# A change to a kernel

A Trainium2 kernel in Tile for eight cores. Each change is traced through the code before it is run; then its result is given, and at the end why.

## The inputs

From the reference program:

~~~python
kernel_name = 'mk_macaron_d1_jaxref_r8_867f2d'
_drawn_inputs = setup_float32
def setup_float32(seed: int=0):
    np.random.seed(seed)
    _w = jnp.asarray
    def _L0_attn_setup():
        import jax, jax.numpy as jnp
        import numpy as np
        B, L, D = (2, 256, 128)
        H, HD = (16, 64)
        LD = 32
        key = jax.random.key(0)
        ks = jax.random.split(key, 6)
        s = lambda fan_in: 1.0 / np.sqrt(fan_in)
        x_bld = jax.random.normal(ks[0], (B, L, D), dtype=jnp.float32)
        Wq = jax.random.normal(ks[1], (D, H, HD), dtype=jnp.float32) * s(D)
        Wkv_down = jax.random.normal(ks[2], (D, LD), dtype=jnp.float32) * s(D)
        Wk_up = jax.random.normal(ks[3], (LD, H, HD), dtype=jnp.float32) * s(LD)
        Wv_up = jax.random.normal(ks[4], (LD, H, HD), dtype=jnp.float32) * s(LD)
        Wout = jax.random.normal(ks[5], (H, HD, D), dtype=jnp.float32) * s(H * HD)
        return {'x_bld': x_bld, 'Wq': Wq, 'Wkv_down': Wkv_down, 'Wk_up': Wk_up, 'Wv_up': Wv_up, 'Wout': Wout}
    _L0_attn_in = _L0_attn_setup()
    def _L0_ffn_setup():
        import jax, jax.numpy as jnp
        import numpy as np
        INT4_QMAX = 7.0
        def simulate_quantize_int4(w):
            scale = jnp.max(jnp.abs(w)) / INT4_QMAX
            q = jnp.clip(jnp.round(w / scale), -8.0, 7.0)
            return q * scale
        key = jax.random.key(0)
        k_x, k_w, k_bias, k_a, k_b = jax.random.split(key, 5)
        d_in, features, rank = (128, 128, 16)
        x = jax.random.normal(k_x, (4, 1024, d_in), dtype=jnp.float32)
        kernel = jax.random.normal(k_w, (d_in, features), dtype=jnp.float32)
        bias = jax.random.normal(k_bias, (features,), dtype=jnp.float32)
        a = jax.random.normal(k_a, (d_in, rank), dtype=jnp.float32) * (1.0 / np.sqrt(d_in))
        b = jax.random.normal(k_b, (rank, features), dtype=jnp.float32) * 0.01
        return {'x': x, 'kernel': kernel, 'bias': bias, 'a': a, 'b': b}
    _L0_ffn_in = _L0_ffn_setup()
    _d = {'L0_attn_x_bld': _L0_attn_in['x_bld'], 'L0_attn_Wq': _L0_attn_in['Wq'], 'L0_attn_Wkv_down': _L0_attn_in['Wkv_down'], 'L0_attn_Wk_up': _L0_attn_in['Wk_up'], 'L0_attn_Wv_up': _L0_attn_in['Wv_up'], 'L0_attn_Wout': _L0_attn_in['Wout'], 'L0_ffn_kernel': _L0_ffn_in['kernel'], 'L0_ffn_bias': _L0_ffn_in['bias'], 'L0_ffn_a': _L0_ffn_in['a'], 'L0_ffn_b': _L0_ffn_in['b']}
    _x0 = _d['L0_attn_x_bld']
    _d['L0_attn_x_bld'] = jax.random.normal(jax.random.fold_in(jax.random.key(0), 1), (16, 512, 128), dtype=_x0.dtype)
    del _x0
    return _d
def setup_float32(seed=0):
    import zlib
    import numpy as np
    out = dict(_drawn_inputs(seed))
    spreads = {}
    factors = {'L0_ffn_a': 8.0, 'L0_ffn_b': 8.0}
    for name, (base, spread) in spreads.items():
        noise = np.random.default_rng([zlib.crc32(name.encode()), seed]).standard_normal(out[name].shape)
        drawn = base * np.exp(spread * noise) if base else spread * noise
        out[name] = jnp.asarray(drawn.astype(out[name].dtype))
    for name, factor in factors.items():
        out[name] = (out[name] * factor).astype(out[name].dtype)
    return out
def setup_inputs():
    return {k: jnp.asarray(v).astype(jnp.bfloat16) for k, v in setup_float32(0).items()}
~~~

## The kernel

This version passes the check below.

~~~python
import concourse.bass as bass
from concourse import mybir
from concourse.libnrt import PhysicalAddress, get_dma_mask_from_physical, logical_to_physical_core_id
BF = mybir.dt.bfloat16
F32 = mybir.dt.float32
ALU = mybir.AluOpType
ACTF = mybir.ActivationFunctionType
AX = mybir.AxisListType
NT = 8
MAGIC = 12582912.0
R7 = 0.14285714924335479736328125
def input_shard_spec():
    return {"L0_attn_x_bld": (("core_a", "core_b", "hbm"), None, None)}
def kernel(tc, ins, outs):
    nc = tc.nc
    out = outs[0]
    x = ins["L0_attn_x_bld"]
    Wq, Wkv = ins["L0_attn_Wq"], ins["L0_attn_Wkv_down"]
    Wk, Wv, Wo = ins["L0_attn_Wk_up"], ins["L0_attn_Wv_up"], ins["L0_attn_Wout"]
    kern, bias, la, lb = ins["L0_ffn_kernel"], ins["L0_ffn_bias"], ins["L0_ffn_a"], ins["L0_ffn_b"]
    V, S, G, PE = nc.vector, nc.scalar, nc.gpsimd, nc.tensor
    with tc.sbuf_pool(name="cst", bufs=1) as cst, \
         tc.sbuf_pool(name="wk", bufs=2) as wk, \
         tc.sbuf_pool(name="pp", bufs=6) as pp, \
         tc.psum_pool(name="ps", bufs=2) as ps, \
         tc.psum_pool(name="py", bufs=2) as py, \
         tc.psum_pool(name="pm", bufs=2) as pm:
        def m_tile(shape, dt, name):
            return pm.tile(shape, dt, name=name, tag="m")
        x_sb = cst.tile([128, NT, 128], BF, name="x_sb")
        xv = x.rearrange("b (t p) d -> p (b t) d", p=128)
        kern_sb = cst.tile([128, 128], BF, name="kern_sb")
        wq_sb = cst.tile([128, 8, 128], BF, name="wq_sb")
        wk_sb = cst.tile([32, 8, 128], BF, name="wk_sb")
        a_sb = cst.tile([128, 16], BF, name="a_sb")
        b_sb = cst.tile([16, 128], BF, name="b_sb")
        wkv_sb = cst.tile([128, 32], BF, name="wkv_sb")
        bias_bc = cst.tile([128, 128], BF, name="bias_bc")
        wv_sb = cst.tile([32, 8, 128], BF, name="wv_sb")
        wo_sb = cst.tile([128, 8, 128], BF, name="wo_sb")
        nc.sync.dma_start(out=kern_sb[:], in_=kern[:, :])
        S.dma_start(out=x_sb[:, 0:4, :], in_=xv[:, 0:4, :])
        nc.sync.dma_start(out=a_sb[:], in_=la[:, :])
        S.dma_start(out=wk_sb[:], in_=Wk.rearrange("c (p two) k -> c p (two k)", two=2))
        S.preload_act_table_set("natural_log_exp_and_others")
        nc.sync.dma_start(out=b_sb[:], in_=lb[:, :])
        nc.sync.dma_start(out=wq_sb[:], in_=Wq.rearrange("d (p two) k -> d p (two k)", two=2))
        nc.sync.dma_start(out=wkv_sb[:], in_=Wkv[:, :])
        nc.sync.dma_start(out=bias_bc[:], in_=bias.rearrange("(o f) -> o f", o=1).to_broadcast((128, 128)))
        nc.sync.dma_start(out=x_sb[:, 4:8, :], in_=xv[:, 4:8, :])
        nc.sync.dma_start(out=wv_sb[:], in_=Wv.rearrange("c (p two) k -> c p (two k)", two=2))
        nc.sync.dma_start(out=wo_sb[:], in_=Wo.rearrange("(p two) k o -> (two k) p o", two=2))
        ones = cst.tile([128, 128], BF, name="ones")
        ident = cst.tile([128, 128], BF, name="ident")
        cen = cst.tile([128, 128], BF, name="cen")
        wkT = cst.tile([128, 8, 2, 32], BF, name="wkT")
        wkvZ = cst.tile([128, 640], BF, name="wkvZ")
        eps = cst.tile([128, 1], F32, name="eps")
        mhalf = cst.tile([128, 4], F32, name="mhalf")
        v1 = cst.tile([128, NT, 33], BF, name="v1")
        wvT = cst.tile([128, 8, 128], BF, name="wvT")
        recv = cst.tile([128, 8, NT, 128], BF, name="recv")
        V.memset(ones[:], 1.0)
        G.memset(cen[:], -1.0 / 128)
        G.affine_select(out=ident[:], in_=ones[:], pattern=[[-1, 128]], base=0, channel_multiplier=1,
                        compare_op=ALU.is_equal, fill=0.0)
        G.affine_select(out=cen[:], in_=cen[:], pattern=[[-1, 128]], base=0, channel_multiplier=1,
                        compare_op=ALU.not_equal, fill=127.0 / 128)
        V.memset(wkT[:], 0.0)
        V.memset(wkvZ[:], 0.0)
        V.memset(eps[:], 1e-5)
        V.memset(v1[:], 1.0)
        V.memset(mhalf[:], -0.5)
        V.memset(wvT[:], 0.0)
        G.memset(recv[:, :, 6:8, :], 0.0)
        x1 = cst.tile([128, NT, 128], BF, name="x1")
        xpb = cst.tile([128, NT, 128], F32, name="xpb")
        x1nT = cst.tile([128, NT, 128], BF, name="x1nT")
        xT = cst.tile([128, NT, 128], BF, name="xT")
        latZ = cst.tile([128, NT, 4, 128], BF, name="latZ")
        qT = cst.tile([128, 2, 4, 512], BF, name="qT")
        r_all = cst.tile([128, NT, 16], F32, name="r_all")
        weff = cst.tile([128, 128], BF, name="weff")
        wc = cst.tile([128, 128], BF, name="wc")
        hb = cst.tile([128, 128], BF, name="hb")
        wqk = cst.tile([128, 4, 128], BF, name="wqk")
        wvo = cst.tile([128, 4, 128], BF, name="wvo")
        osb = cst.tile([128, NT, 128], BF, name="osb")
        def weights_quant():
            small = lambda n: cst.tile([128, 1], F32, name=n)
            amax = cst.tile([128, 1], BF, name="amax")
            V.tensor_reduce(out=amax[:], in_=kern_sb[:], axis=AX.X, op=ALU.max, apply_absolute_value=True)
            pa = m_tile([1, 128], BF, "pa")
            PE.transpose(pa[:], amax[:], ident[:])
            gmax = cst.tile([1, 1], BF, name="gmax")
            V.tensor_reduce(out=gmax[:], in_=pa[:], axis=AX.X, op=ALU.max)
            pg = m_tile([128, 1], F32, "pg")
            PE.matmul(pg[:], ones[0:1, :], gmax[:], start=True, stop=True)
            yield
            rg, gm, s0, e0, e1, scale = small("rg"), small("gm"), small("s0"), small("e0"), small("e1"), small("scale")
            rinv, d0, d1, nd, hs = small("rinv"), small("d0"), small("d1"), small("nd"), small("hs")
            q0 = cst.tile([128, 128], F32, name="q0")
            q1 = cst.tile([128, 128], F32, name="q1")
            V.tensor_copy(gm[:], pg[:])
            V.reciprocal(rg[:], pg[:])
            V.tensor_scalar(out=s0[:], in0=gm[:], scalar1=R7, scalar2=None, op0=ALU.mult)
            V.tensor_scalar(out=rinv[:], in0=rg[:], scalar1=7.0, scalar2=None, op0=ALU.mult)
            V.scalar_tensor_tensor(out=e0[:], in0=s0[:], scalar=-8.0, in1=gm[:], op0=ALU.mult, op1=ALU.add)
            V.tensor_scalar(out=q0[:], in0=kern_sb[:], scalar1=rinv[:], scalar2=384.0, op0=ALU.mult, op1=ALU.add)
            V.tensor_tensor(out=e1[:], in0=e0[:], in1=s0[:], op=ALU.add)
            V.tensor_scalar(out=q0[:], in0=q0[:], scalar1=-384.0, scalar2=None, op0=ALU.add)
            V.scalar_tensor_tensor(out=scale[:], in0=e1[:], scalar=R7, in1=s0[:], op0=ALU.mult, op1=ALU.add)
            V.scalar_tensor_tensor(out=d0[:], in0=scale[:], scalar=-8.0, in1=gm[:], op0=ALU.mult, op1=ALU.add)
            V.tensor_scalar(out=hs[:], in0=scale[:], scalar1=0.5, scalar2=None, op0=ALU.mult)
            V.tensor_tensor(out=d1[:], in0=d0[:], in1=scale[:], op=ALU.add)
            V.tensor_tensor(out=nd[:], in0=d1[:], in1=rg[:], op=ALU.mult)
            V.scalar_tensor_tensor(out=q1[:], in0=q0[:], scalar=nd[:], in1=q0[:], op0=ALU.mult, op1=ALU.add)
            V.tensor_scalar(out=q1[:], in0=q1[:], scalar1=MAGIC, scalar2=-MAGIC, op0=ALU.add, op1=ALU.add)
            V.tensor_scalar(out=q1[:], in0=q1[:], scalar1=-8.0, scalar2=7.0, op0=ALU.max, op1=ALU.min)
            yield
            pat = m_tile([16, 128], BF, "pat")
            PE.transpose(pat[:], a_sb[:], ident[:])
            aT = cst.tile([16, 128], BF, name="aT")
            S.mul(aT[:], pat[:], 0.5)
            pab = m_tile([128, 128], F32, "pab")
            PE.matmul(pab[:], aT[:], b_sb[:], start=True, stop=True)
            V.scalar_tensor_tensor(out=weff[:], in0=q1[:], scalar=hs[:], in1=pab[:], op0=ALU.mult, op1=ALU.add)
            yield
            pc = m_tile([128, 128], F32, "pc")
            PE.matmul(pc[:], cen[:], weff[:], start=True, stop=True)
            S.copy(wc[:], pc[:])
            yield
        def weights_qk():
            wqT = cst.tile([128, 8, 128], BF, name="wqT")
            pk = m_tile([128, 8, 32], BF, "pk")
            for i in range(8):
                PE.transpose(pk[:, i, :], wk_sb[:, i, :], ident[0:32, 0:32])
            S.copy(wkT[0:64, :, 0, :], pk[0:64, :, :])
            S.copy(wkT[64:128, :, 1, :], pk[64:128, :, :])
            yield
            for half in range(2):
                pt = m_tile([128, 4, 128], BF, "pt")
                for i in range(4):
                    PE.transpose(pt[:, i, :], wq_sb[:, half * 4 + i, :], ident[:])
                S.copy(wqT[:, half * 4:half * 4 + 4, :], pt[:])
                yield
            pw = m_tile([128, 8, 64], F32, "pw")
            for i in range(8):
                PE.matmul(pw[:, i, :], wqT[:, i, :], wkT[:, i, :, :], start=(i == 0), stop=(i == 7), skip_group_check=True)
            S.copy(wqk[:], pw[:].rearrange("p (g i) c -> p g (i c)", g=4))
            V.tensor_copy(wkvZ[:].rearrange("p (r z) -> p r z", z=160)[:, :, 0:32],
                          wkv_sb[:].unsqueeze(1).to_broadcast((128, 4, 32)))
            yield
        def weights_vo():
            pv = m_tile([128, 8, 32], BF, "pv")
            for i in range(8):
                PE.transpose(pv[:, i, :], wv_sb[:, i, :], ident[0:32, 0:32])
            for par in range(2):
                for hh in range(2):
                    V.tensor_copy(
                        wvT[hh * 64:hh * 64 + 64, par::2, par * 64 + hh * 32:par * 64 + hh * 32 + 32],
                        pv[hh * 64:hh * 64 + 64, par::2, :])
            yield
            po = m_tile([128, 4, 128], F32, "po")
            for i in range(8):
                PE.matmul(po[:, i // 2, :], wvT[:, i, :], wo_sb[:, i, :], start=(i == 0), stop=(i == 7),
                          skip_group_check=True)
            V.tensor_copy(wvo[:], po[:])
            yield
        def stats(src, n, fast):
            st = wk.tile([128, 4, 6], F32, name="st")
            mv = wk.tile([128, 4, 2], F32, name="mv")
            rs = wk.tile([128, 4], F32, name="rs")
            for i in range(n):
                V.bn_stats(out=st[:, i, :], in_=src[:, i, :])
            for i in range(n):
                V.bn_aggr(out=mv[:, i, :], in_=st[:, i, :])
            ve = wk.tile([128, 4], F32, name="ve")
            if fast:
                S.activation(ve[:, 0:n], mv[:, 0:n, 1], ACTF.Ln, bias=eps[:])
                S.activation(rs[:, 0:n], ve[:, 0:n], ACTF.Exp, scale=-0.5)
            else:
                G.tensor_scalar(out=ve[:, 0:n], in0=mv[:, 0:n, 1], scalar1=1e-5, scalar2=None, op0=ALU.add)
                G.tensor_tensor(out=rs[:, 0:n], in0=ve[:, 0:n], in1=mhalf[:, 0:n], op=ALU.pow)
            return mv, rs
        def norm(src, mv, rs, i, dst):
            V.tensor_scalar(out=dst, in0=src, scalar1=mv[:, i, 0:1], scalar2=rs[:, i:i + 1],
                            op0=ALU.subtract, op1=ALU.mult)
        rs1 = {}
        def raw(t0, n, on_act):
            cp = S.copy if on_act else V.tensor_copy
            mv, rs = stats(x_sb[:, t0:t0 + n, :], n, on_act)
            for i in range(n):
                rs1[t0 + i] = rs[:, i:i + 1]
            pt = m_tile([128, n, 128], BF, "ptx")
            for i in range(n):
                PE.transpose(pt[:, i, :], x_sb[:, t0 + i, :], ident[:])
            cp(xT[:, t0:t0 + n, :], pt[:])
            yield
        def bias_add(t0, n):
            G.tensor_tensor(out=xpb[:, t0:t0 + n, :], in0=x_sb[:, t0:t0 + n, :],
                            in1=hb[:].unsqueeze(1).to_broadcast((128, n, 128)), op=ALU.add)
        def front(t, on_act, act_rs):
            b, c0 = t // 4, (t % 4) * 128
            cp = S.copy if on_act else V.tensor_copy
            pf = m_tile([128, 128], F32, "pf")
            PE.matmul(pf[:], xT[:, t, :], wc[:], start=True, stop=True)
            V.scalar_tensor_tensor(out=x1[:, t, :], in0=pf[:], scalar=rs1[t], in1=xpb[:, t, :], op0=ALU.mult, op1=ALU.add)
            xn2 = wk.tile([128, 128], BF, name="xn2")
            mv, rs = stats(x1[:, t:t + 1, :], 1, act_rs)
            norm(x1[:, t, :], mv, rs, 0, xn2[:])
            yield
            pt2 = m_tile([128, 128], BF, "pt2")
            PE.transpose(pt2[:], xn2[:], ident[:])
            cp(x1nT[:, t, :], pt2[:])
            yield
            pl = m_tile([128, 4, 128], F32, "pl")
            for j in range(4):
                PE.matmul(pl[:, j, :], wkvZ[:, j * 128:j * 128 + 128], x1nT[:, t, :], start=(j == 0), stop=(j == 3),
                          skip_group_check=True)
            cp(latZ[:, t, :, :], pl[:])
            pq = m_tile([128, 4, 128], F32, "pq")
            for g in range(4):
                PE.matmul(pq[:, g, :], wqk[:, g, :], x1nT[:, t, :], start=(g == 0), stop=(g == 3), skip_group_check=True)
            V.tensor_copy(qT[:, b, :, c0:c0 + 128], pq[:])
            yield
            pvv = m_tile([128, 32], F32, "pvv")
            PE.matmul(pvv[:], x1nT[:, t, :], wkv_sb[:], start=True, stop=True)
            V.tensor_copy(v1[:, t, 0:32], pvv[:])
            yield
        def tail(t, yn, last):
            pt = m_tile([128, 4, 128], BF, "pty")
            for g in range(4):
                PE.transpose(pt[:, g, :], yn[:, g, :, :].rearrange("p a c -> p (a c)"), ident[:])
            ynT = wk.tile([128, 4, 128], BF, name="ynT")
            V.tensor_copy(ynT[:], pt[:])
            yield
            po = m_tile([128, 128], F32, "pox")
            for g in range(4):
                PE.matmul(po[:], ynT[:, g, :], wvo[:, g, :], start=(g == 0), stop=(g == 3))
            x2 = wk.tile([128, 1, 128], BF, name="x2")
            V.tensor_tensor(out=x2[:, 0, :], in0=po[:], in1=x1[:, t, :], op=ALU.add)
            yield
            x2b = wk.tile([128, 128], F32, name="x2b")
            pt3 = m_tile([128, 128], BF, "pt3")
            PE.transpose(pt3[:], x2[:, 0, :], ident[:])
            xT3 = wk.tile([128, 128], BF, name="xT3")
            mv, rs = stats(x2, 1, last)
            (S.copy if last else V.tensor_copy)(xT3[:], pt3[:])
            (V if last else G).tensor_tensor(out=x2b[:], in0=x2[:, 0, :], in1=hb[:], op=ALU.add)
            yield
            pf = m_tile([128, 128], F32, "pf3")
            PE.matmul(pf[:], xT3[:], wc[:], start=True, stop=True)
            V.scalar_tensor_tensor(out=osb[:, t, :], in0=pf[:], scalar=rs[:, 0:1], in1=x2b[:], op0=ALU.mult, op1=ALU.add)
            yield
        chunks = []
        for t in range(NT):
            for jp in range(2):
                kbs = [t % 4] + list(range(t % 4))
                for i, kb in enumerate(kbs):
                    chunks.append((t // 4, t % 4, jp, kb, i == 0, i == len(kbs) - 1))
        state = {}
        def emit_S(c):
            b, qt, jp, kb, first, last = c
            s = ps.tile([128, 2, 4, 128], F32, name="s")
            for jj in range(2):
                PE.matmul(s[:, jj, :, :], latZ[:, b * 4 + kb, jp * 2 + jj, :],
                          qT[:, b, :, qt * 128:qt * 128 + 128], start=True, stop=True)
            p = pp.tile([128, 2, 4, 128], BF, name="p")
            S.activation(p[:], s[:], ACTF.Exp, scale=0.125)
            if kb == qt:
                G.affine_select(out=p[:], in_=p[:], pattern=[[0, 8], [1, 128]], base=0, channel_multiplier=-1,
                                compare_op=ALU.is_ge, fill=0.0)
            return p
        def emit_AV(c, p):
            b, qt, jp, kb, first, last = c
            t = b * 4 + qt
            if first:
                state["y", t, jp] = py.tile([128, 4, 2, 33], F32, name="y")
                if jp == 0:
                    state["yn", t] = wk.tile([128, 4, 4, 32], BF, name="yn")
            y, yn = state["y", t, jp], state["yn", t]
            for g in range(4):
                for jj in range(2):
                    PE.matmul(y[:, g, jj, :], p[:, jj, g, :], v1[:, b * 4 + kb, :],
                              start=first and g == 0 and jj == 0, stop=last and g == 3 and jj == 1,
                              skip_group_check=True)
            if last:
                rr = r_all[:, t, jp * 8:jp * 8 + 8].rearrange("p (g j) -> p g j", g=4)
                V.reciprocal(rr, y[:, :, :, 32])
                V.tensor_tensor(out=yn[:, :, jp * 2:jp * 2 + 2, :], in0=y[:, :, :, 0:32],
                                in1=rr.unsqueeze(3).to_broadcast((128, 4, 2, 32)), op=ALU.mult)
                if jp == 1:
                    tails.append((t, tail(t, yn, t == NT - 1)))
        fronts, tails = [], []
        def step(q):
            while q:
                if next(q[0][1], 0) == 0:
                    t = q.pop(0)[0]
                    if q is tails:
                        finished(t)
                    continue
                return True
            return False
        def need(t):
            while any(tt == t for tt, _ in fronts):
                step(fronts)
        ov = out.rearrange("(r b) (t p) d -> p r (b t) d", r=8, p=128)
        def broadcast(i, t0, n):
            inc = cc.remote_dma_broadcast_einops(recv[:, :, t0:t0 + n, :], osb[:, t0:t0 + n, :],
                                                 remote_sem=cc.sems[i], repeat="R p t c -> S p R t c")
            cc.wait_inc(cc.sems[i], inc, acquire=[recv[:, :, t0:t0 + n, :]])
            for r in range(8):
                nc.sync.dma_start(out=ov[:, r, t0:t0 + n, :], in_=recv[:, r, t0:t0 + n, :])
        def finished(t):
            if t == 3:
                broadcast(0, 0, 4)
            if t == 5:
                broadcast(1, 4, 2)
        with tc.collective(replica_groups=[list(range(8))], shared_outs=[recv[:]], sems=4) as cc:
            S.mul(hb[:], bias_bc[:], 0.5)
            bias_add(0, 1)
            bias_add(1, 3)
            wq_g, qk_g, f0 = weights_quant(), weights_qk(), front(0, True, True)
            next(wq_g)
            for _ in raw(0, 4, True):
                pass
            next(wq_g)
            next(qk_g)
            next(wq_g)
            next(qk_g), next(qk_g)
            next(wq_g)
            for _ in range(3):
                next(f0, 0), next(qk_g, 0)
            for _ in f0:
                pass
            f1 = front(1, True, True)
            for _ in f1:
                pass
            fronts.append((-1, weights_vo()))
            fronts.append((2, front(2, False, False)))
            fronts.append((3, front(3, False, False)))
            bias_add(4, 4)
            fronts.append((-1, raw(4, 4, False)))
            for t in range(4, NT):
                fronts.append((t, front(t, False, False)))
            pend = []
            LAG = 2
            for i, c in enumerate(chunks):
                need(c[0] * 4 + c[1])
                p = emit_S(c)
                pend.append((c, p))
                if len(pend) > LAG:
                    emit_AV(*pend.pop(0))
                step(tails)
                step(fronts)
            while pend:
                emit_AV(*pend.pop(0))
                step(tails)
            while tails:
                step(tails)
            for arm in tc.SwitchCoreId([mybir.EngineType.Pool], n=128):
                rank = arm.logical % 8
                root = logical_to_physical_core_id(arm.logical - rank, trn_type="TRN2")
                me = arm.pa.phys
                for i, t in enumerate((6, 7)):
                    if rank:
                        pa = PhysicalAddress.from_phys(root)
                        cc.remote_dma(recv[:, rank, t, :], osb[:, t, :], remote_sem=cc.sems[2 + i], pid=pa.pnc,
                                      routing_id=pa.rid, dma_engine_mask=get_dma_mask_from_physical(me, root))
                    else:
                        total = sum(bin(get_dma_mask_from_physical(
                            logical_to_physical_core_id(arm.logical + r, trn_type="TRN2"), me)).count("1")
                            for r in range(1, 8))
                        G.tensor_copy(recv[:, 0, t, :], osb[:, t, :])
                        cc.wait_inc(cc.sems[2 + i], total, acquire=[recv[:, :, t, :]])
            for t in (6, 7):
                for r in range(0, 8, 2):
                    (nc.sync if r % 4 else S).dma_start(out=ov[:, r:r + 2, t, :], in_=recv[:, r:r + 2, t, :])
~~~

## The check

Each version is built for the chip and then run in the instruction-level simulator with its race detector on. The run must end, and the outputs must be finite and agree with the reference within bounds. A version can fail by a data race, a semaphore race, a deadlock, NaN or inf, wrong values, a read of memory that it has not written, or a refusal by the build. The simulator fills memory that was never written with NaN and refuses most reads of bytes that still belong to an earlier tile. Tile gives a tile its slot at its first write; tiles of one tag take their slots in the order in which the code first writes them, while other ready work may be reordered; a deadlock over slots is found when the kernel is built.

## Change 1, to the kernel above

~~~diff
--- before.py
+++ after.py
@@ -73,11 +73,16 @@
         V.memset(mhalf[:], -0.5)
         V.memset(wvT[:], 0.0)
         G.memset(recv[:, :, 6:8, :], 0.0)
+        warm = cst.tile([128, 512], BF, name="warm")
+        V.memset(warm[:], 0.0)
         x1 = cst.tile([128, NT, 128], BF, name="x1")
         xpb = cst.tile([128, NT, 128], F32, name="xpb")
         x1nT = cst.tile([128, NT, 128], BF, name="x1nT")
         xT = cst.tile([128, NT, 128], BF, name="xT")
         latZ = cst.tile([128, NT, 4, 128], BF, name="latZ")
+        lat4 = cst.tile([128, 4, 128], BF, name="lat4")
+        wkv4 = cst.tile([128, 4, 32], BF, name="wkv4")
+        V.memset(latZ[:, 4:8, :, :], 0.0)
         qT = cst.tile([128, 2, 4, 512], BF, name="qT")
         r_all = cst.tile([128, NT, 16], F32, name="r_all")
         weff = cst.tile([128, 128], BF, name="weff")
@@ -86,71 +91,59 @@
         wqk = cst.tile([128, 4, 128], BF, name="wqk")
         wvo = cst.tile([128, 4, 128], BF, name="wvo")
         osb = cst.tile([128, NT, 128], BF, name="osb")
-        def weights_quant():
-            small = lambda n: cst.tile([128, 1], F32, name=n)
-            amax = cst.tile([128, 1], BF, name="amax")
-            V.tensor_reduce(out=amax[:], in_=kern_sb[:], axis=AX.X, op=ALU.max, apply_absolute_value=True)
-            pa = m_tile([1, 128], BF, "pa")
-            PE.transpose(pa[:], amax[:], ident[:])
-            gmax = cst.tile([1, 1], BF, name="gmax")
-            V.tensor_reduce(out=gmax[:], in_=pa[:], axis=AX.X, op=ALU.max)
-            pg = m_tile([128, 1], F32, "pg")
-            PE.matmul(pg[:], ones[0:1, :], gmax[:], start=True, stop=True)
-            yield
-            rg, gm, s0, e0, e1, scale = small("rg"), small("gm"), small("s0"), small("e0"), small("e1"), small("scale")
-            rinv, d0, d1, nd, hs = small("rinv"), small("d0"), small("d1"), small("nd"), small("hs")
-            q0 = cst.tile([128, 128], F32, name="q0")
-            q1 = cst.tile([128, 128], F32, name="q1")
-            V.tensor_copy(gm[:], pg[:])
-            V.reciprocal(rg[:], pg[:])
-            V.tensor_scalar(out=s0[:], in0=gm[:], scalar1=R7, scalar2=None, op0=ALU.mult)
-            V.tensor_scalar(out=rinv[:], in0=rg[:], scalar1=7.0, scalar2=None, op0=ALU.mult)
-            V.scalar_tensor_tensor(out=e0[:], in0=s0[:], scalar=-8.0, in1=gm[:], op0=ALU.mult, op1=ALU.add)
-            V.tensor_scalar(out=q0[:], in0=kern_sb[:], scalar1=rinv[:], scalar2=384.0, op0=ALU.mult, op1=ALU.add)
-            V.tensor_tensor(out=e1[:], in0=e0[:], in1=s0[:], op=ALU.add)
-            V.tensor_scalar(out=q0[:], in0=q0[:], scalar1=-384.0, scalar2=None, op0=ALU.add)
-            V.scalar_tensor_tensor(out=scale[:], in0=e1[:], scalar=R7, in1=s0[:], op0=ALU.mult, op1=ALU.add)
-            V.scalar_tensor_tensor(out=d0[:], in0=scale[:], scalar=-8.0, in1=gm[:], op0=ALU.mult, op1=ALU.add)
-            V.tensor_scalar(out=hs[:], in0=scale[:], scalar1=0.5, scalar2=None, op0=ALU.mult)
-            V.tensor_tensor(out=d1[:], in0=d0[:], in1=scale[:], op=ALU.add)
-            V.tensor_tensor(out=nd[:], in0=d1[:], in1=rg[:], op=ALU.mult)
-            V.scalar_tensor_tensor(out=q1[:], in0=q0[:], scalar=nd[:], in1=q0[:], op0=ALU.mult, op1=ALU.add)
-            V.tensor_scalar(out=q1[:], in0=q1[:], scalar1=MAGIC, scalar2=-MAGIC, op0=ALU.add, op1=ALU.add)
-            V.tensor_scalar(out=q1[:], in0=q1[:], scalar1=-8.0, scalar2=7.0, op0=ALU.max, op1=ALU.min)
-            yield
-            pat = m_tile([16, 128], BF, "pat")
-            PE.transpose(pat[:], a_sb[:], ident[:])
-            aT = cst.tile([16, 128], BF, name="aT")
-            S.mul(aT[:], pat[:], 0.5)
-            pab = m_tile([128, 128], F32, "pab")
-            PE.matmul(pab[:], aT[:], b_sb[:], start=True, stop=True)
-            V.scalar_tensor_tensor(out=weff[:], in0=q1[:], scalar=hs[:], in1=pab[:], op0=ALU.mult, op1=ALU.add)
-            yield
-            pc = m_tile([128, 128], F32, "pc")
-            PE.matmul(pc[:], cen[:], weff[:], start=True, stop=True)
-            S.copy(wc[:], pc[:])
-            yield
-        def weights_qk():
-            wqT = cst.tile([128, 8, 128], BF, name="wqT")
-            pk = m_tile([128, 8, 32], BF, "pk")
-            for i in range(8):
-                PE.transpose(pk[:, i, :], wk_sb[:, i, :], ident[0:32, 0:32])
-            S.copy(wkT[0:64, :, 0, :], pk[0:64, :, :])
-            S.copy(wkT[64:128, :, 1, :], pk[64:128, :, :])
-            yield
-            for half in range(2):
-                pt = m_tile([128, 4, 128], BF, "pt")
-                for i in range(4):
-                    PE.transpose(pt[:, i, :], wq_sb[:, half * 4 + i, :], ident[:])
-                S.copy(wqT[:, half * 4:half * 4 + 4, :], pt[:])
-                yield
-            pw = m_tile([128, 8, 64], F32, "pw")
-            for i in range(8):
-                PE.matmul(pw[:, i, :], wqT[:, i, :], wkT[:, i, :, :], start=(i == 0), stop=(i == 7), skip_group_check=True)
-            S.copy(wqk[:], pw[:].rearrange("p (g i) c -> p g (i c)", g=4))
-            V.tensor_copy(wkvZ[:].rearrange("p (r z) -> p r z", z=160)[:, :, 0:32],
-                          wkv_sb[:].unsqueeze(1).to_broadcast((128, 4, 32)))
-            yield
+        def small(n):
+            return cst.tile([128, 1], F32, name=n)
+        def warm_up(n):
+            for _ in range(n):
+                pz = ps.tile([128, 2, 4, 128], F32, name="s")
+                PE.matmul(pz[:, 0, :, :], ident[:], warm[:], start=True, stop=True)
+        def stats(src, n, mv):
+            st = wk.tile([128, 4, 6], F32, name="st")
+            for i in range(n):
+                V.bn_stats(out=st[:, i, :], in_=src[:, i, :])
+            for i in range(n):
+                V.bn_aggr(out=mv[:, i, :], in_=st[:, i, :])
+        def rstd(mv, n, on_act):
+            ve = wk.tile([128, 4], F32, name="ve")
+            rs = wk.tile([128, 4], F32, name="rs")
+            if on_act:
+                S.activation(ve[:, 0:n], mv[:, 0:n, 1], ACTF.Ln, bias=eps[:])
+                S.activation(rs[:, 0:n], ve[:, 0:n], ACTF.Exp, scale=-0.5)
+            else:
+                G.tensor_scalar(out=ve[:, 0:n], in0=mv[:, 0:n, 1], scalar1=1e-5, scalar2=None, op0=ALU.add)
+                G.tensor_tensor(out=rs[:, 0:n], in0=ve[:, 0:n], in1=mhalf[:, 0:n], op=ALU.pow)
+            return rs
+        def new_mv():
+            return wk.tile([128, 4, 2], F32, name="mv")
+        def norm(src, mv, rs, i, dst):
+            V.tensor_scalar(out=dst, in0=src, scalar1=mv[:, i, 0:1], scalar2=rs[:, i:i + 1],
+                            op0=ALU.subtract, op1=ALU.mult)
+        def ffn_psum(t, w, xt):
+            pf = m_tile([128, 128], F32, "pf")
+            PE.matmul(pf[:], xt, w[:], start=True, stop=True)
+            return pf
+        def put_x1(t, pf, rs):
+            V.scalar_tensor_tensor(out=x1[:, t, :], in0=pf[:], scalar=rs, in1=xpb[:, t, :], op0=ALU.mult, op1=ALU.add)
+        def q_psum(t):
+            pq = m_tile([128, 4, 128], F32, "pq")
+            for g in range(4):
+                PE.matmul(pq[:, g, :], wqk[:, g, :], x1nT[:, t, :], start=(g == 0), stop=(g == 3), skip_group_check=True)
+            return pq
+        def lat_psum(t):
+            pl = m_tile([128, 4, 128], F32, "pl")
+            for j in range(4):
+                PE.matmul(pl[:, j, :], wkvZ[:, j * 128:j * 128 + 128], x1nT[:, t, :], start=(j == 0), stop=(j == 3),
+                          skip_group_check=True)
+            return pl
+        def v_proj(t):
+            pvv = m_tile([128, 32], F32, "pvv")
+            PE.matmul(pvv[:], x1nT[:, t, :], wkv_sb[:], start=True, stop=True)
+            V.tensor_copy(v1[:, t, 0:32], pvv[:])
+        def q_cols(t):
+            return qT[:, t // 4, :, (t % 4) * 128:(t % 4) * 128 + 128]
+        def bias_add(t0, n):
+            G.tensor_tensor(out=xpb[:, t0:t0 + n, :], in0=x_sb[:, t0:t0 + n, :],
+                            in1=hb[:].unsqueeze(1).to_broadcast((128, n, 128)), op=ALU.add)
         def weights_vo():
             pv = m_tile([128, 8, 32], BF, "pv")
             for i in range(8):
@@ -167,66 +160,53 @@
                           skip_group_check=True)
             V.tensor_copy(wvo[:], po[:])
             yield
-        def stats(src, n, fast):
-            st = wk.tile([128, 4, 6], F32, name="st")
-            mv = wk.tile([128, 4, 2], F32, name="mv")
-            rs = wk.tile([128, 4], F32, name="rs")
-            for i in range(n):
-                V.bn_stats(out=st[:, i, :], in_=src[:, i, :])
-            for i in range(n):
-                V.bn_aggr(out=mv[:, i, :], in_=st[:, i, :])
-            ve = wk.tile([128, 4], F32, name="ve")
-            if fast:
-                S.activation(ve[:, 0:n], mv[:, 0:n, 1], ACTF.Ln, bias=eps[:])
-                S.activation(rs[:, 0:n], ve[:, 0:n], ACTF.Exp, scale=-0.5)
-            else:
-                G.tensor_scalar(out=ve[:, 0:n], in0=mv[:, 0:n, 1], scalar1=1e-5, scalar2=None, op0=ALU.add)
-                G.tensor_tensor(out=rs[:, 0:n], in0=ve[:, 0:n], in1=mhalf[:, 0:n], op=ALU.pow)
-            return mv, rs
-        def norm(src, mv, rs, i, dst):
-            V.tensor_scalar(out=dst, in0=src, scalar1=mv[:, i, 0:1], scalar2=rs[:, i:i + 1],
-                            op0=ALU.subtract, op1=ALU.mult)
-        rs1 = {}
-        def raw(t0, n, on_act):
-            cp = S.copy if on_act else V.tensor_copy
-            mv, rs = stats(x_sb[:, t0:t0 + n, :], n, on_act)
-            for i in range(n):
-                rs1[t0 + i] = rs[:, i:i + 1]
-            pt = m_tile([128, n, 128], BF, "ptx")
-            for i in range(n):
-                PE.transpose(pt[:, i, :], x_sb[:, t0 + i, :], ident[:])
-            cp(xT[:, t0:t0 + n, :], pt[:])
-            yield
-        def bias_add(t0, n):
-            G.tensor_tensor(out=xpb[:, t0:t0 + n, :], in0=x_sb[:, t0:t0 + n, :],
-                            in1=hb[:].unsqueeze(1).to_broadcast((128, n, 128)), op=ALU.add)
-        def front(t, on_act, act_rs):
-            b, c0 = t // 4, (t % 4) * 128
-            cp = S.copy if on_act else V.tensor_copy
-            pf = m_tile([128, 128], F32, "pf")
-            PE.matmul(pf[:], xT[:, t, :], wc[:], start=True, stop=True)
-            V.scalar_tensor_tensor(out=x1[:, t, :], in0=pf[:], scalar=rs1[t], in1=xpb[:, t, :], op0=ALU.mult, op1=ALU.add)
-            xn2 = wk.tile([128, 128], BF, name="xn2")
-            mv, rs = stats(x1[:, t:t + 1, :], 1, act_rs)
-            norm(x1[:, t, :], mv, rs, 0, xn2[:])
-            yield
-            pt2 = m_tile([128, 128], BF, "pt2")
-            PE.transpose(pt2[:], xn2[:], ident[:])
-            cp(x1nT[:, t, :], pt2[:])
-            yield
-            pl = m_tile([128, 4, 128], F32, "pl")
+        def raw4():
+            mv = new_mv()
+            stats(x_sb[:, 4:8, :], 4, mv)
+            state["rs4"] = rstd(mv, 4, False)
+            pt = m_tile([128, 4, 128], BF, "ptx")
+            for i in range(4):
+                PE.transpose(pt[:, i, :], x_sb[:, 4 + i, :], ident[:])
+            V.tensor_copy(xT[:, 4:8, :], pt[:])
+            yield
+        def front1():
+            rs = state["rs4"]
+            mvs = []
+            for t in range(4, 8):
+                put_x1(t, ffn_psum(t, wc, xT[:, t, :]), rs[:, t - 4:t - 3])
+                yield
+            for t0 in (4, 6):
+                mv = new_mv()
+                stats(x1[:, t0:t0 + 2, :], 2, mv)
+                mvs.append((mv, rstd(mv, 2, False)))
+                yield
+            xn2 = wk.tile([128, 4, 128], BF, name="xn4")
+            for t in range(4, 8):
+                mv, rs2 = mvs[(t - 4) // 2]
+                norm(x1[:, t, :], mv, rs2, (t - 4) % 2, xn2[:, t - 4, :])
+                if t % 2:
+                    yield
+            pt2 = m_tile([128, 4, 128], BF, "pt2")
+            for i in range(4):
+                PE.transpose(pt2[:, i, :], xn2[:, i, :], ident[:])
+            V.tensor_copy(x1nT[:, 4:8, :], pt2[:])
+            yield
+            xf = x1nT[:, 4:8, :].rearrange("p t c -> p (t c)")
+            pl = m_tile([128, 512], F32, "pl4")
+            PE.matmul(pl[:], wkv4[:].rearrange("p r c -> p (r c)"), xf, start=True, stop=True)
+            V.tensor_copy(lat4[:], pl[:].rearrange("p (t c) -> p t c", t=4))
             for j in range(4):
-                PE.matmul(pl[:, j, :], wkvZ[:, j * 128:j * 128 + 128], x1nT[:, t, :], start=(j == 0), stop=(j == 3),
-                          skip_group_check=True)
-            cp(latZ[:, t, :, :], pl[:])
-            pq = m_tile([128, 4, 128], F32, "pq")
+                nc.sync.dma_start(out=latZ[32 * j:32 * j + 32, 4:8, j, :], in_=lat4[32 * j:32 * j + 32, :, :])
+            yield
             for g in range(4):
-                PE.matmul(pq[:, g, :], wqk[:, g, :], x1nT[:, t, :], start=(g == 0), stop=(g == 3), skip_group_check=True)
-            V.tensor_copy(qT[:, b, :, c0:c0 + 128], pq[:])
-            yield
-            pvv = m_tile([128, 32], F32, "pvv")
-            PE.matmul(pvv[:], x1nT[:, t, :], wkv_sb[:], start=True, stop=True)
-            V.tensor_copy(v1[:, t, 0:32], pvv[:])
+                pq = m_tile([128, 512], F32, "pq4")
+                PE.matmul(pq[:], wqk[:, g, :], xf, start=True, stop=True)
+                V.tensor_copy(qT[:, 1, g, :], pq[:])
+                yield
+            pvv = m_tile([128, 4, 32], F32, "pvv4")
+            for i in range(4):
+                PE.matmul(pvv[:, i, :], x1nT[:, 4 + i, :], wkv_sb[:], start=(i == 0), stop=(i == 3), skip_group_check=True)
+            V.tensor_copy(v1[:, 4:8, 0:32], pvv[:])
             yield
         def tail(t, yn, last):
             pt = m_tile([128, 4, 128], BF, "pty")
@@ -240,17 +220,18 @@
                 PE.matmul(po[:], ynT[:, g, :], wvo[:, g, :], start=(g == 0), stop=(g == 3))
             x2 = wk.tile([128, 1, 128], BF, name="x2")
             V.tensor_tensor(out=x2[:, 0, :], in0=po[:], in1=x1[:, t, :], op=ALU.add)
+            mv = new_mv()
+            stats(x2, 1, mv)
+            rs = rstd(mv, 1, last)
             yield
             x2b = wk.tile([128, 128], F32, name="x2b")
             pt3 = m_tile([128, 128], BF, "pt3")
             PE.transpose(pt3[:], x2[:, 0, :], ident[:])
             xT3 = wk.tile([128, 128], BF, name="xT3")
-            mv, rs = stats(x2, 1, last)
-            (S.copy if last else V.tensor_copy)(xT3[:], pt3[:])
+            V.tensor_copy(xT3[:], pt3[:])
             (V if last else G).tensor_tensor(out=x2b[:], in0=x2[:, 0, :], in1=hb[:], op=ALU.add)
             yield
-            pf = m_tile([128, 128], F32, "pf3")
-            PE.matmul(pf[:], xT3[:], wc[:], start=True, stop=True)
+            pf = ffn_psum(t, wc, xT3[:])
             V.scalar_tensor_tensor(out=osb[:, t, :], in0=pf[:], scalar=rs[:, 0:1], in1=x2b[:], op0=ALU.mult, op1=ALU.add)
             yield
         chunks = []
@@ -302,64 +283,167 @@
                     continue
                 return True
             return False
-        def need(t):
-            while any(tt == t for tt, _ in fronts):
-                step(fronts)
         ov = out.rearrange("(r b) (t p) d -> p r (b t) d", r=8, p=128)
         def broadcast(i, t0, n):
             inc = cc.remote_dma_broadcast_einops(recv[:, :, t0:t0 + n, :], osb[:, t0:t0 + n, :],
                                                  remote_sem=cc.sems[i], repeat="R p t c -> S p R t c")
             cc.wait_inc(cc.sems[i], inc, acquire=[recv[:, :, t0:t0 + n, :]])
-            for r in range(8):
-                nc.sync.dma_start(out=ov[:, r, t0:t0 + n, :], in_=recv[:, r, t0:t0 + n, :])
+            for t in range(t0, t0 + n):
+                nc.sync.dma_start(out=ov[:, :, t, :], in_=recv[:, :, t, :])
         def finished(t):
             if t == 3:
                 broadcast(0, 0, 4)
             if t == 5:
                 broadcast(1, 4, 2)
         with tc.collective(replica_groups=[list(range(8))], shared_outs=[recv[:]], sems=4) as cc:
+          with tc.manual_schedule(engines={mybir.EngineType.PE, mybir.EngineType.Activation, mybir.EngineType.DVE}):
+            amax = cst.tile([128, 1], BF, name="amax")
+            V.tensor_reduce(out=amax[:], in_=kern_sb[:], axis=AX.X, op=ALU.max, apply_absolute_value=True)
+            pa = m_tile([1, 128], BF, "pa")
+            PE.transpose(pa[:], amax[:], ident[:])
+            gmax = cst.tile([1, 1], BF, name="gmax")
+            V.tensor_reduce(out=gmax[:], in_=pa[:], axis=AX.X, op=ALU.max)
+            pg = m_tile([128, 1], F32, "pg")
+            PE.matmul(pg[:], ones[0:1, :], gmax[:], start=True, stop=True)
             S.mul(hb[:], bias_bc[:], 0.5)
             bias_add(0, 1)
             bias_add(1, 3)
-            wq_g, qk_g, f0 = weights_quant(), weights_qk(), front(0, True, True)
-            next(wq_g)
-            for _ in raw(0, 4, True):
-                pass
-            next(wq_g)
-            next(qk_g)
-            next(wq_g)
-            next(qk_g), next(qk_g)
-            next(wq_g)
-            for _ in range(3):
-                next(f0, 0), next(qk_g, 0)
-            for _ in f0:
-                pass
-            f1 = front(1, True, True)
-            for _ in f1:
-                pass
-            fronts.append((-1, weights_vo()))
-            fronts.append((2, front(2, False, False)))
-            fronts.append((3, front(3, False, False)))
+            rg, gm, s0, e0, e1, scale = small("rg"), small("gm"), small("s0"), small("e0"), small("e1"), small("scale")
+            rinv, d0, d1, nd, hs = small("rinv"), small("d0"), small("d1"), small("nd"), small("hs")
+            q0 = cst.tile([128, 128], F32, name="q0")
+            q1 = cst.tile([128, 128], F32, name="q1")
+            V.tensor_copy(gm[:], pg[:])
+            V.reciprocal(rg[:], pg[:])
+            V.tensor_scalar(out=s0[:], in0=gm[:], scalar1=R7, scalar2=None, op0=ALU.mult)
+            V.tensor_scalar(out=rinv[:], in0=rg[:], scalar1=7.0, scalar2=None, op0=ALU.mult)
+            V.scalar_tensor_tensor(out=e0[:], in0=s0[:], scalar=-8.0, in1=gm[:], op0=ALU.mult, op1=ALU.add)
+            V.tensor_scalar(out=q0[:], in0=kern_sb[:], scalar1=rinv[:], scalar2=384.0, op0=ALU.mult, op1=ALU.add)
+            V.tensor_tensor(out=e1[:], in0=e0[:], in1=s0[:], op=ALU.add)
+            mv0 = new_mv()
+            stats(x_sb[:, 0:1, :], 1, mv0)
+            rs0 = rstd(mv0, 1, True)
+            V.scalar_tensor_tensor(out=scale[:], in0=e1[:], scalar=R7, in1=s0[:], op0=ALU.mult, op1=ALU.add)
+            V.tensor_scalar(out=q0[:], in0=q0[:], scalar1=-384.0, scalar2=None, op0=ALU.add)
+            V.scalar_tensor_tensor(out=d0[:], in0=scale[:], scalar=-8.0, in1=gm[:], op0=ALU.mult, op1=ALU.add)
+            V.tensor_scalar(out=hs[:], in0=scale[:], scalar1=0.5, scalar2=None, op0=ALU.mult)
+            V.tensor_tensor(out=d1[:], in0=d0[:], in1=scale[:], op=ALU.add)
+            V.tensor_tensor(out=nd[:], in0=d1[:], in1=rg[:], op=ALU.mult)
+            xn0 = cst.tile([128, 128], BF, name="xn0")
+            norm(x_sb[:, 0, :], mv0, rs0, 0, xn0[:])
+            V.scalar_tensor_tensor(out=q1[:], in0=q0[:], scalar=nd[:], in1=q0[:], op0=ALU.mult, op1=ALU.add)
+            pat = m_tile([16, 128], BF, "pat")
+            PE.transpose(pat[:], a_sb[:], ident[:])
+            aT = cst.tile([16, 128], BF, name="aT")
+            S.mul(aT[:], pat[:], 0.5)
+            pk = m_tile([128, 8, 32], BF, "pk")
+            for i in range(8):
+                PE.transpose(pk[:, i, :], wk_sb[:, i, :], ident[0:32, 0:32])
+            S.copy(wkT[0:64, :, 0, :], pk[0:64, :, :])
+            S.copy(wkT[64:128, :, 1, :], pk[64:128, :, :])
+            wqT = cst.tile([128, 8, 128], BF, name="wqT")
+            for half in range(2):
+                pt = ps.tile([128, 4, 128], BF, name="ptq", tag="s")
+                for i in range(4):
+                    PE.transpose(pt[:, i, :], wq_sb[:, half * 4 + i, :], ident[:])
+                S.copy(wqT[:, half * 4:half * 4 + 4, :], pt[:])
+            pab = m_tile([128, 128], F32, "pab")
+            PE.matmul(pab[:], aT[:], b_sb[:], start=True, stop=True)
+            V.tensor_scalar(out=q1[:], in0=q1[:], scalar1=MAGIC, scalar2=-MAGIC, op0=ALU.add, op1=ALU.add)
+            pt = ps.tile([128, 4, 128], BF, name="ptx", tag="s")
+            PE.transpose(pt[:, 0, :], xn0[:], ident[:])
+            for i in range(1, 4):
+                PE.transpose(pt[:, i, :], x_sb[:, i, :], ident[:])
+            S.copy(xT[:, 0:4, :], pt[:])
+            V.tensor_scalar(out=q1[:], in0=q1[:], scalar1=-8.0, scalar2=7.0, op0=ALU.max, op1=ALU.min)
+            pw = ps.tile([128, 8, 64], F32, name="pw", tag="s")
+            for i in range(8):
+                PE.matmul(pw[:, i, :], wqT[:, i, :], wkT[:, i, :, :], start=(i == 0), stop=(i == 7), skip_group_check=True)
+            V.scalar_tensor_tensor(out=weff[:], in0=q1[:], scalar=hs[:], in1=pab[:], op0=ALU.mult, op1=ALU.add)
+            pf0 = ffn_psum(0, weff, xT[:, 0, :])
+            V.tensor_tensor(out=x1[:, 0, :], in0=pf0[:], in1=xpb[:, 0, :], op=ALU.add)
+            pc = m_tile([128, 128], F32, "pc")
+            PE.matmul(pc[:], cen[:], weff[:], start=True, stop=True)
+            S.copy(wc[:], pc[:])
+            S.copy(wqk[:], pw[:].rearrange("p (g i) c -> p g (i c)", g=4))
+            mva = new_mv()
+            stats(x1[:, 0:1, :], 1, mva)
+            rsa = rstd(mva, 1, True)
+            V.tensor_copy(wkvZ[:].rearrange("p (r z) -> p r z", z=160)[:, :, 0:32],
+                          wkv_sb[:].unsqueeze(1).to_broadcast((128, 4, 32)))
+            mv1 = new_mv()
+            stats(x_sb[:, 1:4, :], 3, mv1)
+            rs1 = rstd(mv1, 3, True)
+            xn2 = cst.tile([128, 4, 128], BF, name="xn2")
+            norm(x1[:, 0, :], mva, rsa, 0, xn2[:, 0, :])
+            pt2 = m_tile([128, 128], BF, "pt2")
+            PE.transpose(pt2[:], xn2[:, 0, :], ident[:])
+            S.copy(x1nT[:, 0, :], pt2[:])
+            pf1 = ffn_psum(1, wc, xT[:, 1, :])
+            put_x1(1, pf1, rs1[:, 0:1])
+            pq = q_psum(0)
+            S.copy(q_cols(0)[:, 0:2, :], pq[:, 0:2, :])
+            V.tensor_copy(q_cols(0)[:, 2:4, :], pq[:, 2:4, :])
+            pl = lat_psum(0)
+            S.copy(latZ[:, 0, 0:2, :], pl[:, 0:2, :])
+            V.tensor_copy(latZ[:, 0, 2:4, :], pl[:, 2:4, :])
+            p_0 = emit_S(chunks[0])
+            mvb = new_mv()
+            stats(x1[:, 1:2, :], 1, mvb)
+            rsb = rstd(mvb, 1, True)
+            p_1 = emit_S(chunks[1])
+            norm(x1[:, 1, :], mvb, rsb, 0, xn2[:, 1, :])
+            v_proj(0)
+            pt2 = m_tile([128, 128], BF, "pt2")
+            PE.transpose(pt2[:], xn2[:, 1, :], ident[:])
+            V.tensor_copy(x1nT[:, 1, :], pt2[:])
+            for t in (2, 3):
+                put_x1(t, ffn_psum(t, wc, xT[:, t, :]), rs1[:, t - 1:t])
+            pq = q_psum(1)
+            S.copy(q_cols(1)[:, 0:2, :], pq[:, 0:2, :])
+            V.tensor_copy(q_cols(1)[:, 2:4, :], pq[:, 2:4, :])
+            pl = lat_psum(1)
+            S.copy(latZ[:, 1, 0:2, :], pl[:, 0:2, :])
+            V.tensor_copy(latZ[:, 1, 2:4, :], pl[:, 2:4, :])
+            mvc = new_mv()
+            stats(x1[:, 2:4, :], 2, mvc)
+            rsc = rstd(mvc, 2, False)
+            v_proj(1)
+            def front0(t):
+                norm(x1[:, t, :], mvc, rsc, t - 2, xn2[:, t, :])
+                yield
+                pt2 = m_tile([128, 128], BF, "pt2")
+                PE.transpose(pt2[:], xn2[:, t, :], ident[:])
+                V.tensor_copy(x1nT[:, t, :], pt2[:])
+                yield
+                V.tensor_copy(q_cols(t), q_psum(t)[:])
+                yield
+                V.tensor_copy(latZ[:, t, :, :], lat_psum(t)[:])
+                v_proj(t)
+                yield
+            V.tensor_copy(wkv4[:], wkv_sb[:].unsqueeze(1).to_broadcast((128, 4, 32)))
             bias_add(4, 4)
-            fronts.append((-1, raw(4, 4, False)))
-            for t in range(4, NT):
-                fronts.append((t, front(t, False, False)))
-            pend = []
-            LAG = 2
-            for i, c in enumerate(chunks):
+            fronts += [(2, front0(2)), (-1, weights_vo()), (3, front0(3)), (-1, raw4()), (4, front1())]
+            def need(t):
+                while any(tt >= 0 and tt <= t for tt, _ in fronts):
+                    step(fronts)
+            pend = [(chunks[0], p_0), (chunks[1], p_1)]
+            LAG = 3
+            for c in chunks[2:]:
                 need(c[0] * 4 + c[1])
                 p = emit_S(c)
                 pend.append((c, p))
+                if len(fronts) > 2:
+                    step(fronts)
+                step(tails)
+                step(fronts)
                 if len(pend) > LAG:
                     emit_AV(*pend.pop(0))
-                step(tails)
-                step(fronts)
             while pend:
                 emit_AV(*pend.pop(0))
                 step(tails)
             while tails:
                 step(tails)
-            for arm in tc.SwitchCoreId([mybir.EngineType.Pool], n=128):
+          for arm in tc.SwitchCoreId([mybir.EngineType.Pool], n=128):
                 rank = arm.logical % 8
                 root = logical_to_physical_core_id(arm.logical - rank, trn_type="TRN2")
                 me = arm.pa.phys
@@ -372,8 +456,8 @@
                         total = sum(bin(get_dma_mask_from_physical(
                             logical_to_physical_core_id(arm.logical + r, trn_type="TRN2"), me)).count("1")
                             for r in range(1, 8))
-                        G.tensor_copy(recv[:, 0, t, :], osb[:, t, :])
-                        cc.wait_inc(cc.sems[2 + i], total, acquire=[recv[:, :, t, :]])
-            for t in (6, 7):
-                for r in range(0, 8, 2):
-                    (nc.sync if r % 4 else S).dma_start(out=ov[:, r:r + 2, t, :], in_=recv[:, r:r + 2, t, :])
+                        cc.wait_inc(cc.sems[2 + i], total, acquire=[recv[:, 1:8, t, :]])
+          for t in (6, 7):
+                nc.sync.dma_start(out=ov[:, 0, t, :], in_=osb[:, t, :])
+          for t in (6, 7):
+                nc.sync.dma_start(out=ov[:, 1:8, t, :], in_=recv[:, 1:8, t, :])
~~~

### Trace

1. The diff by hunk:
   - Constants: adds `warm`, `lat4`, `wkv4` and a memset of `latZ[:, 4:8]`.
   - Helpers: the `weights_quant`, `weights_qk`, `raw` and `front` generators become `stats`/`rstd`/`new_mv`/`ffn_psum`/`q_psum`/`lat_psum`/`v_proj`; `warm_up` is defined.
   - Batch 1: `raw4` and `front1` handle four tiles at once, with four DMAs from `lat4` into `latZ`.
   - Tail: stats move one stage earlier; `pf` comes from `ffn_psum`.
   - Broadcast: four output DMAs by t replace eight by r.
   - Main: PE, Activation and DVE run under `manual_schedule`. The prologue is written out, `front0` added, LAG goes 2 to 3, and AV moves after the steps.
   - End: the root's copy into `recv[:, 0]` is dropped, `acquire` becomes `recv[:, 1:8]`, and row block 0 is sent from `osb`.

2. Names. `warm_up` is never called, so `warm` is written and never read, which is harmless. `state` is filled in `raw4` and assigned before the collective. `mvc`, `rsc` and `xn2` exist before `front0` runs. `front1` reads `state["rs4"]` only when first stepped, which is after `raw4`.

3. PSUM space: `s` is 2 x 4 KiB (4 banks), `y` is 1056 bytes in 2 banks, `m` 2 banks. That totals 8. The tag "s" tiles `ptq` (1 KiB), `ptx` and `pw` (2 KiB) fit a slot.

4. With three engines in written order, can the prologue hang on slots of "m"? The order is pa, pg, pat, pk, pab, pf0, pc, pt2, pf1, pq, pl, pvv, pt2, pf, pf, pq, pl, pvv.
   - pat needs pa read by `gmax`; pk needs pg read by `gm` and `rg`; pab needs `S.mul(aT...)`; pf0 needs the two `wkT` copies; pc needs `weff`. Every one is written before the new tile's matmul.
   - pt2 needs pf0 read by x1[0]; pf1 needs `S.copy(wc...)`; pq needs the x1nT copy; pl needs `put_x1(1...)`; pvv needs both halves of pq read. All are earlier too.
   - Tag "s": ptq0, ptq1, ptx, pw, s(c0), s(c1). The last two wait for the `xT` copy and `S.copy(wqk...)`, both earlier. No cycle here.

5. Do ACT and DVE wait on each other crosswise? ACT order: hb, rs0, aT, wkT, wqT, xT, wc, wqk, rsa, rs1, x1nT[0], q, lat, exp c0, rsb, exp c1. DVE: norm xn0 needs rs0, whose stats precede it. `norm(x1[:, 0...])` needs rsa; before it on DVE are stats of mva and mv1, which ACT needs for rsa and rs1. x1nT[0] on ACT comes after rs1 and needs that norm. mv1 precedes the norm on DVE, so the chain runs forward only.

6. `wk` tags `mv` and `rs` have two slots. `mv`: mv0 s0, mva s1, mv1 s0, mvb s1, mvc s0. `rs`: rs0 s0, rsa s1, rs1 s0, rsb s1, rsc s1. rsc's write comes after the last reads of rsb and of rs1 (`put_x1(3)`), written before it; mv1 needs xn0's norm. Good so far. The loop holds more: mvc and rsc until front0(3)'s norm, rs4 until put_x1(7), two `front1` pairs until their norms. Does a tail's `new_mv` fall inside, blocking DVE on its own later norm?

7. The loop by hand; until `fronts` is down to 2 each trip steps it twice.
   - c2: F2 norm, F2 transpose. c3: F2 q, F2 lat and v; AV(c0).
   - c4: vo 1, vo 2; AV(c1) adds tail 0.
   - c5: F3 norm (mvc, rsc free), tail0.1, F3 transpose.
   - c6: F3 q, tail0.2 takes mv s1 and rs s0 (mvb, rs1 free), F3 lat.
   - c7: raw4 takes mv s0, rs s1; tail0.3; put_x1(4).
   - c8: tail0.4 frees rs s0; put_x1(5); AV(c5) adds tail 1.
   - c9: tail1.1; put_x1(6). c10: tail1.2 takes mv s1, rs s0; put_x1(7) frees rs4.
   - c11: tail1.3; front1 stats of 4, 5 take mv s0, rs s1.
   - c12: tail1.4 frees rs s0; stats of 6, 7 take mv s1, rs s0.
   - c13: tail 1 ends, no tail left; norms 4, 5. c14: norms 6, 7; AV(c11) adds tail 2.
   - c15: tail2.1. c16: tail2.2 takes mv s0, rs s1, already freed.
   The window where both pairs are held, c12 to c14, contains no tail allocation. The suspicion closes, narrowly.

8. Data readiness. c6 (t=2): qT and latZ were done at c3. c12 (t=3): F3 was popped at c7. c20 (t=4): `need(4)` drains `front1`, including qT g=3 and v1. tail0.2 reads `wvo`, done at c4. The `p` pool of 6 holds at most four pending.

9. `front1` DMAs: `wkv4` repeats the 32 columns four times, so lat4 row 32j+c is latent c. It lands in `latZ[32j:32j+32, 4:8, j, :]`; the other rows are the memset zeros. That is what `wkvZ` with stride 160 gives. Memset, DMA and the later matmul are tracked on the same tile.

10. Values. Tile 0 uses normalised `xn0` with `weff`; the others use raw x, centred `wc` and rstd. `rs1[:, t - 1:t]` for t=2, 3 and `rs1[:, 0:1]` for t=1 match stats over tiles 1 to 3. `rs[:, t - 4:t - 3]` matches tiles 4 to 7. The quantiser statements are the same with legal reordering: `scale` needs e1 and s0 only.

11. `S.copy(... pq[:, 0:2, :])` beside `V.tensor_copy(... pq[:, 2:4, :])` read one bank from two engines. The Trainium skill's PSUM page says even two reads collide. Tile orders any pair of engines on one bank of a tensor, so semaphores separate them; the same holds for pl.

12. The end. The root waits `total` on sems 2 and 3 as before and acquires blocks 1 to 7, exactly what the last DMAs read. Block 0 comes from the root's own `osb`, which is the value formerly copied. On other ranks blocks 1 to 7 are the memset zeros, written bytes. `ov[:, :, t, :]` and `recv[:, :, t, :]` are both [128, 8, 128].

13. Pool is not in the manual set; its broadcast sends precede its waits, and each core's send reads only its own tiles, so likely no core waits in a ring.

14. The riskiest access is the `mv`/`rs` slot reuse by `front1` between tails. It is closed by tail1.4 preceding the stats of 6 and 7 and by tail 2 not starting until c15. No fault was found; the forecast is a pass.

Verdict before the run: it passes the check (chance of passing: 80 in 100).

### Result

The version passed the check.

## Why change 1 passed

A near version read memory that it had not written, or went out of bounds:

~~~text
concourse.bass_interp.WorkerFailure: Worker process crashed during simulation: 1 (exit code 1), 2 (exit code 1), 3 (exit code 1), 4 (exit code 1), 5 (exit code 1), 6 (exit code 1), 7 (exit code 1), 8 (exit code 1)
Worker 1 raised RuntimeError: Attempt to read data for sbuf tensor wvo_173 (id: 40) accessed memory that's uninitialized
(The other workers' errors are in this exception's `raised`, and on stderr.)
~~~

From that version to this one:

~~~diff
--- before.py
+++ after.py
@@ -433,4 +433,6 @@
                 p = emit_S(c)
                 pend.append((c, p))
+                if len(fronts) > 2:
+                    step(fronts)
                 step(tails)
                 step(fronts)
~~~

It holds because `wvo` is written before `tail` first reads it, and only the stepping order arranges that. `weights_vo` is second in `fronts`, behind `front0(2)`, and its second stage writes `wvo`; the second stage of `tail` reads it in the `po` matmuls. Tile takes dependencies from the order of the code, so a read traced before the write gets no wait for it.

With `if len(fronts) > 2: step(fronts)`, each trip that begins with more than two entries in `fronts` steps it twice. `front0(2)` does its four stages in c2 and c3, and c4 runs both stages of `weights_vo`. Tail 0 is added at the end of c4, runs its first stage in c5 and reads `wvo` in c6.

Without those lines, `front0(2)` spends c2 to c5, one stage a trip. In c6 `need(2)` pops it and runs the first `weights_vo` stage. Then `step(tails)`, which stands before `step(fronts)`, runs tail 0's second stage, and `wvo` is written only after it. The message names `wvo_173` as uninitialized; it does not name the instruction, but the `po` matmuls in `tail` are the only statement in the code that reads `wvo`.

The rule comes from code and message together. In the kernel before the change, `weights_vo` stood first in `fronts`, which protected the same read.

The trace in hindsight. The forecast was right. Step 8 decided it, with "`tail0.2` reads `wvo`, done at c4", resting on the trips of step 7. Recounted, those trips hold: `weights_vo` finishes in c4, tail 0 reads in c6. Step 14 ranks "`mv`/`rs` slot reuse" as the riskiest access; the near run shows a closer one, since without the two added lines the `wvo` read comes before its write.

Step 13 is false in "its broadcast sends precede its waits": as called here, `cc.wait_inc` executes nothing on Pool; later accesses to the acquired buffers wait. Its conclusion stands. Two small counts are also off, without effect on the forecast: step 1's "four output DMAs by t" holds for the first broadcast only, since the second has two, and `ptx` in step 3 is bfloat16 and takes 1 KiB, not 2. The pass settles the slot doubts of steps 4 to 7 for the build; chip behaviour was not run.

To carry over. When work is emitted by stepping generators from several queues, count by hand the trip in which each shared tile is written and the trip in which another queue first reads it, including the order of the step calls inside one trip.
